# A change to a kernel

A Trainium2 kernel in raw Bass. Each change is traced through the code before it is run; then its result is given, and at the end why.

## The inputs

From the reference program:

~~~python
kernel_name = 'mk_seq_postln_d2_jaxref_r8_69c835'
~~~

The reference program's inputs, by name, type and shape:

~~~text
L0_attn_x: float32 [8, 256, 256]
L0_attn_W_Q: float32 [16, 128, 256]
L0_attn_W_K: float32 [16, 128, 256]
L0_attn_W_V: float32 [16, 128, 256]
L0_attn_W_O: float32 [16, 256, 128]
L0_ffn_gate_w: float32 [256, 32]
L0_ffn_wg: float32 [32, 256, 96]
L0_ffn_wu: float32 [32, 256, 96]
L0_ffn_wd: float32 [32, 96, 256]
L0_ffn_sg: float32 [256, 192]
L0_ffn_su: float32 [256, 192]
L0_ffn_sd: float32 [192, 256]
L1_attn_in_proj_w: float32 [1160, 256]
L1_attn_conv_w: float32 [640, 4]
L1_attn_conv_b: float32 [640]
L1_attn_dt_bias: float32 [8]
L1_attn_A_log: float32 [8]
L1_attn_D: float32 [8]
L1_attn_norm_w: float32 [512]
L1_attn_out_proj_w: float32 [256, 512]
L1_ffn_gate_w: float32 [16, 256]
L1_ffn_expert_up_w: float32 [16, 352, 256]
L1_ffn_expert_down_w: float32 [16, 256, 176]
L1_ffn_shared_up_w: float32 [704, 256]
L1_ffn_shared_down_w: float32 [256, 352]
~~~

## The kernel

This version passes the check below. Parts that the changes do not touch are left out, as marked.

~~~python
from collections import namedtuple
from contextlib import ExitStack
import concourse.bass as bass
from concourse import mybir
F32 = mybir.dt.float32
F32R = mybir.dt.float32r
I32 = mybir.dt.int32
ALU = mybir.AluOpType
ACT = mybir.ActivationFunctionType
AX = mybir.AxisListType
P = 128
BATCH, SEQ, D = 8, 256, 256
# ... lines 13 to 33 left out
L0 = dict(layer=0, experts=32, width=96, shared=192, top=6, rows=32, reuse=3)
L1 = dict(layer=1, experts=16, width=176, shared=352, top=4, groups=4, top_groups=2, rows=16, reuse=11)
LAYERS = L0, L1
for _l in LAYERS:
    _l["lead"] = -(-_l["shared"] // P)
    _l["tiles"] = _l["lead"] + _l["experts"] * _l["width"] // P
    _l["combs"] = _l["experts"] * _l["rows"] // P
E, NH, HP, NS, TAPS = 512, 8, 64, 64, 4
EJ = E // P
CJ = EJ + 1
PT = 2 * SEQ
SSM_EPS = 1e-6
ROW = 3 * P
TOP_BYTES = 32512
IN_JOBS = 10
PART = 256
IN_ITEM = L0["tiles"]
L1_ITEM = IN_ITEM + -(-IN_JOBS // 3)
SPLITS = 8
ITEMS = SPLITS * (GROUPS - 1)
assert L1_ITEM + L1["tiles"] <= ITEMS
LAG = 2
HALF = P // 2
ROUTED_QUADS = range(3)
def tiles_of(f, q):
    return f["lead"] if f is L1 and q in ROUTED_QUADS else f["tiles"]
STEP_LIST = [(f, q, j) for f in LAYERS for q in range(QUADS) for j in range(tiles_of(f, q))]
STEPS = len(STEP_LIST)
def step(s):
    return STEP_LIST[s]
def first_step(f, q):
    return STEP_LIST.index((f, q, 0))
def turn_no(f, q):
    return QUADS if f is L1 else q
def shared(s):
    f, _, j = step(s)
    return j < f["lead"]
def packed(s):
    f, _, j = step(s)
    return f["shared"] % P == HALF and j == f["shared"] // P
def ups(s):
    return sum(not packed(i) for i in range(s + 1))
def rows_of(s):
    return slice(HALF, P) if packed(s) else slice(0, P)
def combed(s):
    return sum(not shared(i) for i in range(s + 1))
def comb_blocks():
    for f in LAYERS:
        for q in range(QUADS):
            for m in range(f["combs"] if tiles_of(f, q) > f["lead"] else 0):
                s0 = first_step(f, q) + f["lead"] + m * f["reuse"]
                yield f, q, m, s0, s0 + f["reuse"] - 1
COMBS = list(comb_blocks())
def comb_block(s):
    f, q, j = step(s)
    return (QUADS * L0["combs"] if f is L1 else q * f["combs"]) + (j - f["lead"]) // f["reuse"]
def comb_landed(k):
    return sum(16 * (P // COMBS[i][0]["rows"]) for i in range(k % 2, k + 1, 2))
NORM0 = None, 1, 10, 19
ROUTED_TILES = QUAD * len(ROUTED_QUADS)
SLOT = L1["experts"]
TOP = L1["top"]
WIDTH = L1["width"]
PIECE = WIDTH // 2
BLOCK = 128
BLOCK_BITS = 7
REGION = ROUTED_TILES * P
BLOCKS = (REGION * TOP + SLOT * (BLOCK - 1)) // BLOCK
SPARE = BLOCKS - REGION * TOP // BLOCK
LAST_ROW = SLOT * REGION + (SPARE - 1) * BLOCK
UP = 2 * WIDTH
BW = DC * UP + 2 * D
ZERO_ROWS = 1280
ZEROED = 3
XS_ROWS = ZERO_ROWS * ZEROED * (GROUPS - 1)
assert LAST_ROW + BLOCK <= XS_ROWS and BLOCKS <= P
XB_RING, BW_RING, OUT_RING = 4, 4, 4
assert XB_RING == PAIRS
assert REGION == 3 * 512 and all(v * 171 >> 9 == v // 3 for v in range((LAST_ROW >> 9) + 1))
def region_of(row):
# ... lines 114 to 130 stand in the diff
NORM3 = [COMBINED[PAIRS_OF * (q + 1) - 1] + 1 for q in ROUTED_QUADS]
STORED = [n + 3 for n in NORM3]
WEIGHED = {0: B0 + 12, 1: B0 + 18, 2: B0 + 24}
# ... lines 134 to 141 stand in the diff
        for g in range(v, w):
            at[g] = n + (g - v) * (m - n) // (w - v)
    return at
SLOTS_AT = {}
for _g, _i in sorted(ticks_of_slots(MARKS).items()):
    for _p, _front in enumerate(FRONT):
        SLOTS_AT.setdefault(_i, []).append((_p, _g - _front))
for _o, _i in sorted(ticks_of_slots(LAST_MARKS).items()):
    SLOTS_AT.setdefault(_i, []).append((PAIRS - 1, _o))
def norm_slot(p, c):
    return -3 if p in (0, PAIRS - 1) else -6 + 2 * c
def norm_slots(p):
    return range(norm_slot(p, 0) - 3, norm_slot(p, 0))
def slots_at(i):
    return [(p, o) for p, o in SLOTS_AT.get(i, ()) if norm_slots(p)[0] <= o < END]
def program(nc, x_rows, x_cols, attn_w, l0_gate, l1_gate, w_all, l1_w, ssm_cols, out_w, out):
    with ExitStack() as ctx:
        def sem(name):
            return ctx.enter_context(nc.semaphore(name))
        def dram(name, shape):
            return nc.dram_tensor(name, shape, F32, kind="Internal").ap()
        def hold(eng, semaphore, count):
            if not isinstance(count, int) or count > 0:
                eng.wait_ge(semaphore, count)
                eng.sem_inc(held, 1)
        held = sem("held")
        def wait(eng, semaphore, count):
            if not isinstance(count, int) or count > 0:
                eng.wait_ge(semaphore, count)
        class Region:
            def __init__(self, at):
                self.at = at
            def __call__(self, name, shape, dt=F32):
                size = 4
                for n in shape[1:]:
                    size *= n
                t = nc.alloc_sbuf_tensor_at(name, shape, dt, offset=self.at)
                self.at += -(-size // 64) * 64
                assert self.at <= nc.sbuf_usable_end, (name, self.at)
                return t
        keep = Region(nc.sbuf_base + 64 - nc.sbuf_base % 64)
        ident = keep("ident", [P, P])
        causal_at = keep.at
        causal = keep("causal", [P, 2 * P])
        x = keep("x", [P, TILES, D])
        xT_at = keep.at
        xT_hi = keep("xT_hi", [P, DC, T], F32R)
        xT_lo = keep("xT_lo", [P, DC, T], F32R)
        stats = keep("stats", [P, TILES, 6])
        mv = keep("mv", [P, TILES, 2])
        var, rstd, rtmp = (keep(n, [P, TILES]) for n in ("var", "rstd", "rtmp"))
        psum = ctx.enter_context(nc.psum_tensor("psum", [P, 8, BANK], F32))
        x_loaded = sem("x_loaded")
        const_ready = sem("const_ready")
        ZEROS, TABLES, SENTINELS = 5, 11, 14
        r = Region(keep.at)
        xT_raw = r("xT_raw", [P, DC, T])
        aw_raw = r("aw_raw", [P, WA])
        aw_hi = r("aw_hi", [P, WA], F32R)
        aw_lo = r("aw_lo", [P, WA], F32R)
        qT_first, kT_first = (r(n, [P, 2, HG, 2, P]) for n in ("qT_first", "kT_first"))
        qT_hi, qT_lo = (r(n, [P, 2, HG, 2, P], F32R) for n in ("qT_hi", "qT_lo"))
        kT_hi, kT_lo = (r(n, [P, 2, HG, 2 * SEQ], F32R) for n in ("kT_hi", "kT_lo"))
        v_hi, v_lo = (r(n, [P, 2, 2, HG * DH], F32R) for n in ("v_hi", "v_lo"))
        v_second = r("v_second", [P, 2, 2, HG * DH])
        s_sb = r("s_sb", [P, 2, 3 * P])
        p_sb = r("p_sb", [P, 3, 3 * P])
        pT_hi, pT_lo = (r(n, [P, 2, 2 * P], F32R) for n in ("pT_hi", "pT_lo"))
        pT_last = r("pT_last", [P, 2, P])
        zT_hi, zT_lo = (r(n, [P, 2, SEQ], F32R) for n in ("zT_hi", "zT_lo"))
        neg_max, row_sum, row_inv = (r(n, [P, 3, 2]) for n in ("neg_max", "row_sum", "row_inv"))
        tokens_loaded = [sem(f"tokens_loaded{i}") for i in range(PAIRS)]
        xT_hi_ready, xT_lo_ready = sem("xT_hi_ready"), sem("xT_lo_ready")
        aw_loaded, aw_split = sem("aw_loaded"), sem("aw_split")
        aw_hi_done = sem("aw_hi_done")
        qkv_ready, qkv_hi, qkv_lo = sem("qkv_ready"), sem("qkv_hi"), sem("qkv_lo")
        s_ready, s_masked = sem("s_ready"), sem("s_masked")
        p_ready, r_ready, p_scaled = sem("p_ready"), sem("r_ready"), sem("p_scaled")
        pT_ready, pT_hi_ready, pT_lo_ready = sem("pT_ready"), sem("pT_hi_ready"), sem("pT_lo_ready")
        z_ready, z_hi_ready, z_lo_ready = sem("z_ready"), sem("z_hi_ready"), sem("z_lo_ready")
# ... lines 222 to 296 left out
        ones, before = tables("ones", [P, P]), tables("before", [P, P])
# ... lines 298 to 312 left out
        os = dram("os", [BLOCKS * BLOCK, D])
# ... lines 314 to 323 left out
        mask_ready, rank_ready, rank_read, placed, rows_known, weighed = (
            sem(n) for n in ("mask_ready", "rank_ready", "rank_read", "placed", "rows_known", "weighed"))
        COUNTS, TURNED_ROWS = len(ROUTED_QUADS) + 1, len(ROUTED_QUADS) + 2
        SUMS = len(ROUTED_QUADS) + 1
        scattered = [sem(f"scattered{q}") for q in ROUTED_QUADS]
# ... lines 329 to 399 left out
        def blocks_stored(eng):
            pairs = -(-BLOCKS // 2)
# ... lines 402 to 405 left out
        def _(sp):
# ... lines 407 to 493 left out
            def decay_load(p, hd):
                g = p * NH + hd
                if hd == 0:
                    sp.wait_ge(rows_stored, 16 * p + 16)
                if g >= DECAY_RING:
                    sp.wait_ge(since_ready, g - DECAY_RING + 1)
                sp.dma_start(decay_all[:, g % DECAY_RING, :], decay_dram[p, hd ^ 1].partition_broadcast(P)).then_inc(decay_loaded[g % DECAY_RING], 16)
            def store(q):
                sp.wait_ge(ln_done[3], q + 1)
                sp.dma_start(out.rearrange("(i p) d -> p i d", p=P)[:, QUAD * q:QUAD * (q + 1), :], x[:, QUAD * q:QUAD * (q + 1), :]).then_inc(stored, 16)
            rows_of = {}
            def first_row_of(n):
                key = n // 8
                if key not in rows_of:
                    if n == 0:
                        sp.wait_ge(rows_known, 1)
                    while len(rows_of) > 1:
                        del rows_of[next(iter(rows_of))]
                    _, rows_of[key] = nc.values_load_multi_w_load_instructions(
                        rows_at[0:1, key * 8:key * 8 + 8], engines=[mybir.EngineType.SP], min_val=0, max_val=LAST_ROW,
                        skip_runtime_bounds_check_because="a sum over all experts of rows that exist, whoever chose what")
                return rows_of[key][n % 8]
            def weights_load(n):
                row = first_row_of(n)
                if n == 0:
                    sp.wait_ge(down_done, BREAK)
                wait(sp, b_down_done, n - BW_RING + 1)
                sp.dma_start(bw[:, n % BW_RING, 0:BW], l1_w[bass.ds(region_of(row), 1)].rearrange("a p w -> p (a w)")).then_inc(bw_loaded[n % BW_RING], 16)
            def rows_load(n):
                row = first_row_of(n)
                if n == 0:
                    for q in ROUTED_QUADS:
                        sp.wait_ge(scattered[q], 16 * QUAD_ROWS)
                wait(sp, xb_turned, n - XB_RING + 1)
                sp.dma_start(xb[:, n % XB_RING, :], xs[bass.ds(row, BLOCK)]).then_inc(tokens_loaded[n % XB_RING], 16)
            def block_store(n):
                i, pair = n % 2, n // 2
                if i == 0 and n < BLOCKS - 1:
                    return
                a = n - i
                sp.wait_ge(b_copied, n + 1)
                sp.dma_start(os[a * BLOCK:(n + 1) * BLOCK].rearrange("(i p) d -> p i d", p=P),
                             b_out[:, 2 * (pair % 2):2 * (pair % 2) + i + 1, :]).then_inc(b_stored[pair % 2], 16)
            gu_load(0)
            gu_load(1)
            for i, t in enumerate(TICKS):
                s = t.gate
                if t.block is not None:
                    n = t.block
                    if n + XB_RING < BLOCKS:
                        rows_load(n + XB_RING)
                    if n + BW_RING - 1 < BLOCKS:
                        weights_load(n + BW_RING - 1)
                    if n >= 1:
                        block_store(n - 1)
                if i == K0 - 1:
                    block_store(BLOCKS - 1)
                if s is not None:
                    if s + 2 < STEPS:
                        gu_load(s + 2)
                    d_load(s)
                    for q in range(QUADS):
                        if q and s == NORM0[q] + 13 or q == 0 and s == 0:
                            comb_store(L0, q)
                    if s == 3:
                        sp.dma_start(cols[:], ssm_cols).then_inc(cols_loaded, 16)
                        sp.dma_start(ow_raw[:], out_w).then_inc(cols_loaded, 16)
                for p, o in slots_at(i):
                    for k in range(IN_JOBS):
                        if o == (k if k < JOB_G else 16 + 4 * (k - JOB_G)) - 2:
                            in_load(p, k)
                    if o == 5:
                        later_move(p)
                    if o == 7:
                        rows_store(p)
                    for hd in range(NH):
                        if o == 9 + (2 * hd if hd >= DECAY_RING else 0):
                            decay_load(p, hd)
                    if o == 51 and p not in ROUTED_QUADS:
                        comb_store(L1, p)
# ... lines 574 to 580 stand in the diff
                    for n in range(XB_RING):
                        rows_load(n)
                for q in ROUTED_QUADS:
                    if i == STORED[q]:
                        store(q)
            store(QUADS - 1)
            sp.wait_ge(stored, 16 * QUADS)
        @block.gpsimd
        def _(pool):
            pool.memset(ident[:], 0.0).then_inc(const_ready, 1)
            pool.memset(causal[:], 0.0).then_inc(const_ready, 1)
            pool.wait_ge(const_ready, 2)
            pool.affine_select(out=ident[:], in_=ident[:], compare_op=ALU.not_equal, fill=1.0, base=0,
                               pattern=[[-1, P]], channel_multiplier=1).then_inc(const_ready, 1)
            pool.affine_select(out=causal[:, P:2 * P], in_=causal[:, P:2 * P], compare_op=ALU.is_ge, fill=MASKED,
                               base=0, pattern=[[-1, P]], channel_multiplier=1).then_inc(const_ready, 1)
            pool.memset(zeros[:], 0.0).then_inc(const_ready, 1)
            def low_part(g, part):
                pool.wait_ge(aw_hi_done, 4 * g + part + 1)
                w = slice(part * WK, (part + 1) * WK)
                pool.tensor_tensor(aw_lo[:, w], aw_raw[:, w], aw_hi[:, w].bitcast(F32), ALU.subtract).then_inc(aw_split, 1)
            def split_low(g, k):
                pool.wait_ge(split_hi, SPLITS * g + k + 1)
                pool.tensor_tensor(split_stage[:, k % 2, :, 1, :], raw_stage[:, k % 2, :].rearrange("p (j w) -> p j w", j=3),
                                   split_stage[:, k % 2, :, 0, :].bitcast(F32), ALU.subtract).then_inc(split_lo, 1)
            def group(g):
                split_low(g, 0)
                low_part(g, 3)
                for k in range(1, 5):
                    split_low(g, k)
                low_part(g + 1, 0)
                split_low(g, 5)
                low_part(g + 1, 1)
                low_part(g + 1, 2)
                split_low(g, 6)
                split_low(g, 7)
            for part in range(3):
                low_part(0, part)
            pool.memset(prefix[:], 0.0).then_inc(const_ready, 1)
            pool.memset(ones[:], 1.0).then_inc(const_ready, 1)
            pool.wait_ge(const_ready, TABLES - 4)
            pool.affine_select(out=before[:], in_=ones[:], compare_op=ALU.is_gt, fill=0.0, base=0,
                               pattern=[[1, P]], channel_multiplier=-1).then_inc(const_ready, 1)
            pool.iota(region_start[:], pattern=[[REGION, SLOT]], base=1, channel_multiplier=0,
                      allow_small_or_imprecise_dtypes=True).then_inc(const_ready, 1)
            pool.iota(block_no[:], pattern=[[0, 1]], base=0, channel_multiplier=1, allow_small_or_imprecise_dtypes=True).then_inc(const_ready, 1)
            pool.iota(block_row[:], pattern=[[0, 1]], base=0, channel_multiplier=BLOCK, allow_small_or_imprecise_dtypes=True).then_inc(const_ready, 1)
            group(0)
            with pool.Fori(1, GROUPS - 1) as g:
                group(g)
            low_part(GROUPS - 1, 3)
            for i in range(2):
                pool.memset(choices[i][:], SENTINEL).then_inc(const_ready, 1)
            pool.memset(group_choice[:], SENTINEL).then_inc(const_ready, 1)
            pool.wait_ge(gate_loaded, 2 * 16)
            for i in range(2):
                pool.tensor_copy(gate_w[i]["hi"][:], gate_w[i]["raw"][:]).then_inc(gate_hi_done, 1)
                pool.wait_ge(gate_hi_done, i + 1)
                pool.tensor_tensor(gate_w[i]["lo"][:], gate_w[i]["raw"][:], gate_w[i]["hi"][:].bitcast(F32), ALU.subtract).then_inc(gate_split, 1)
            def combine(s):
                pool.wait_ge(t_ready, s + 1)
                pool.wait_ge(comb_loaded[comb_block(s) % 2], comb_landed(comb_block(s)))
                pool.tensor_tensor(act_sb[:, s % 2, :], act_sb[:, s % 2, :], comb[:, comb_block(s) % 2, :], ALU.mult).then_inc(comb_done, 1)
            def ssm_constants():
                pool.wait_ge(o_added, LAST_OUT)
                for b in range(2):
                    pool.memset(start_row[:, b, 1, :], 0.0)
                    for i in (0, 2):
                        pool.tensor_copy(start_row[:, b, i, :], ident[:])
                pool.memset(ones_col[:], 1.0).then_inc(start_ready, 1)
            def out_low():
                pool.wait_ge(ow_hi_done, 1)
                pool.tensor_tensor(ow_lo[:], ow_raw[:], ow_hi[:].bitcast(F32), ALU.subtract).then_inc(ow_split, 1)
            def mixes(p, hd):
                g = NH * p + hd
                pool.wait_ge(since_ready, g + 1)
                pool.wait_ge(gram_copied, 2 * p + 2)
                pool.tensor_tensor(mix[:, g % MIXES], mix[:, g % MIXES], gram[:], ALU.mult).then_inc(mix_ready, 1)
            def square_add(p, j):
                pool.wait_ge(square_ready, EJ * p + j + 1)
# ... lines 661 to 669 left out
            def gather(u):
                if u == 0:
                    blocks_stored(pool)
                    pool.wait_ge(weighed, len(ROUTED_QUADS))
# ... lines 674 to 678 left out
            for i, t in enumerate(TICKS):
                if t.gate is not None and t.gate < BREAK and not shared(t.gate):
                    combine(t.gate)
                for q in ROUTED_QUADS:
                    for v in range(QUAD_ROWS):
                        if i == SCATTERED[q][v]:
# ... lines 685 to 699 left out
        def _(act):
# ... lines 701 to 865 left out
            for i, t in enumerate(TICKS):
                if t.block == 0:
                    act.wait_ge(down_done, BREAK)
# ... lines 869 to 871 left out
                if t.block is not None:
                    n = t.block
                    if n + 2 < BLOCKS:
                        block_turned(n + 2)
                    if n + 1 < BLOCKS:
                        block_gate(n + 1)
                    block_copy(n)
                if t.gate == BREAK:
                    act.wait_ge(b_down_done, BLOCKS)
# ... lines 881 to 897 left out
                for p, o in slots_at(i):
# ... lines 899 to 924 left out
                    if o == 44:
                        gate_logits_copy(L1, p)
                    if o == 47:
                        gate_score(L1, p)
        @block.vector
        def _(dve):
# ... lines 931 to 1010 left out
            def gate_choose(f, q):
# ... lines 1012 to 1025 left out
                if f is L1 and q in ROUTED_QUADS:
# ... lines 1027 to 1033 left out
                    dve.wait_ge(mask_ready, q + 1)
                    chained(dve.tensor_tensor(weight[:, :, 0:e], mask[:, tiles, :], score[:, :, 0:e], ALU.mult))
                else:
                    to = comb_tok[:, :, 0:e]
                    chained(dve.tensor_scalar(weight[:, :, 0:e], chosen[:, :, 0:e], TAKEN, None, ALU.is_equal))
                    chained(dve.tensor_tensor(weight[:, :, 0:e], weight[:, :, 0:e], score[:, :, 0:e], ALU.mult))
                chained(dve.tensor_reduce(row_stat[:], weight[:, :, 0:e], AX.X, ALU.add))
                chained(dve.tensor_scalar(row_stat[:], row_stat[:], 1e-20, None, ALU.add))
                chained(dve.reciprocal(row_stat[:], row_stat[:]))
                wait(dve, combT_ready, turn_no(f, q))
                dve.tensor_tensor(to, weight[:, :, 0:e], per_row(row_stat[:]).to_broadcast([P, QUAD, e]), ALU.mult).then_inc(comb_ready, 1)
            def gate_copy(f, q):
                n, e = turn_no(f, q), f["experts"]
                dve.wait_ge(combT_ready, n + 1)
                wait(dve, comb_stored, 16 * n)
                dve.tensor_copy(combT[0:e, :], psum[0:e, gate_banks(f["layer"])[2], :]).then_inc(combT_copied, 1)
            def group(g, next_group, norm):
                for i, jobs, more_jobs, u_s, u_t, u_v, u_o in attn_schedule(next_group):
                    if u_s is not None:
                        u = u_s
                        if u >= 2:
                            dve.wait_ge(p_ready, g * UNITS + u - 1)
                        hold(dve, s_ready, g * UNITS + u + 1)
                        dve.tensor_tensor_reduce(s_sb[:, u % 2, 0:P], psum[:, S_BANK + u % 2, 0:P], causal[:, P:2 * P], -SCALE, 3e38,
                                                 ALU.add, ALU.min, neg_max[:, u % 3, 0:1])
                        dve.tensor_tensor_reduce(s_sb[:, u % 2, P:3 * P], psum[:, S_BANK + u % 2, P:3 * P], causal[:], -SCALE, 3e38,
                                                 ALU.add, ALU.min, neg_max[:, u % 3, 1:2]).then_inc(s_masked, 1)
                    if 0 <= i - 1 < UNITS:
                        u = i - 1
                        dve.wait_ge(p_ready, g * UNITS + u + 1)
                        dve.reciprocal(row_inv[:, u % 3, :], row_sum[:, u % 3, :]).then_inc(r_ready, 1)
                        dve.wait_ge(r_ready, g * UNITS + u + 1)
                        dve.tensor_scalar(p_sb[:, u % 3, 0:P], p_sb[:, u % 3, 0:P], row_inv[:, u % 3, 0:1], None, ALU.mult)
                        dve.tensor_scalar(p_sb[:, u % 3, P:3 * P], p_sb[:, u % 3, P:3 * P], row_inv[:, u % 3, 1:2], None,
                                          ALU.mult).then_inc(p_scaled, 1)
                    for bp, j in jobs:
                        qkv_low(g, bp, j)
                    if u_t is not None:
                        u = u_t
                        dve.wait_ge(pT_hi_ready, g * UNITS + u + 1)
                        dve.tensor_tensor(pT_lo[:, u % 2, :], psum[:, PT_BANK, 0:2 * P], pT_hi[:, u % 2, :].bitcast(F32),
                                          ALU.subtract).then_inc(pT_lo_ready, 1)
                    if u_v is not None:
                        u = u_v
                        dve.wait_ge(z_hi_ready, g * UNITS + u + 1)
                        dve.tensor_tensor(zT_lo[:, u % 2, :], psum[:, Z_BANK, 0:SEQ], zT_hi[:, u % 2, :].bitcast(F32),
                                          ALU.subtract).then_inc(z_lo_ready, 1)
                    for bp, j in more_jobs:
                        qkv_low(g, bp, j)
                    if u_o is not None and unit(u_o)[1] == HG - 1:
                        bp, _, b = unit(u_o)
                        dve.wait_ge(o_ready, g * (2 * PAIRS) + 2 * bp + b + 1)
                        two = x[:, 4 * bp + 2 * b:4 * bp + 2 * b + 2, :]
                        dve.tensor_tensor(two, psum[:, O_BANK + b, :].rearrange("p (i d) -> p i d", i=2), two, ALU.add).then_inc(o_added, 1)
                    if norm and i == 8:
                        ln_stats(0, o_added, (GROUPS - 1) * 2 * PAIRS + 2)
                    if norm and i == 9:
                        ln_root(0)
                    if norm and i == 10:
                        ln_rows(0, 0)
                    if norm and i == 14:
                        for c in range(DC):
                            ln_low(0, 0, c)
                    if norm and i == 17:
                        gate_read(L0, 0)
                    if norm and i == 18:
                        gate_choose(L0, 0)
                    if norm and i == 19:
                        gate_copy(L0, 0)
            tokens_low(0)
            for j in range(JOBS):
                qkv_low(0, 0, j)
                if j < PAIRS - 1:
                    tokens_low(j + 1)
            dve.wait_ge(const_ready, 4)
            dve.wait_ge(x_loaded, 16)
            group(0, True, False)
            with dve.Fori(1, GROUPS - 1) as g:
                group(g, True, False)
            group(GROUPS - 1, False, True)
            def rows_placed(q):
                tiles = slice(QUAD * q, QUAD * (q + 1))
                of = place[:, tiles, :]
                dve.wait_ge(rank_ready, q + 1)
                dve.tensor_tensor(of, psum[:, D_BANK, RANK_AT:RANK_AT + QUAD * SLOT].rearrange("p (i e) -> p i e", e=SLOT),
                                  region_start[:].rearrange("p (a e) -> p a e", a=1).to_broadcast([P, QUAD, SLOT]), ALU.add).then_inc(rank_read, 1)
                dve.wait_ge(rank_read, q + 1)
                chained(dve.tensor_tensor(of, of, mask[:, tiles, :], ALU.mult))
                for u in range(QUAD * q, QUAD * (q + 1)):
                    last = dve.max(places[:, u, :], place[:, u, :])
                chained(last)
                dve.tensor_scalar(row_of[:, tiles, 0:TOP], places[:, tiles, 0:TOP], -1.0, None, ALU.add).then_inc(placed, 1)
            def table():
                bank = psum[:, D_BANK, :]
                dve.wait_ge(rank_ready, COUNTS)
                chained(dve.tensor_scalar(count_i[:], bank[:, COUNT_AT:COUNT_AT + SLOT], float(BLOCK - 1), None, ALU.add))
                chained(dve.tensor_scalar(blocks_i[:], count_i[:], BLOCK_BITS, None, ALU.logical_shift_right))
                chained(dve.tensor_copy(blocks_f[:], blocks_i[:]))
                chained(dve.tensor_tensor_scan(blocks_sum[:], ones[:, 0:SLOT], blocks_f[:], 0.0, ALU.mult, ALU.add))
                chained(dve.tensor_tensor(jump[:], blocks_sum[:], blocks_f[:], ALU.subtract))
                chained(dve.scalar_tensor_tensor(shift[:], jump[:], float(BLOCK), region_start[:], ALU.mult, ALU.subtract))
                chained(dve.tensor_scalar(jump[:], blocks_f[:], -float(BLOCK), float(REGION), ALU.mult, ALU.add))
                chained(dve.scalar_tensor_tensor(jump[:], blocks_sum[:], block_no[:, 0:1], jump[:], ALU.is_le, ALU.mult))
                chained(dve.tensor_reduce(first_row[:], jump[:], AX.X, ALU.add))
                dve.tensor_tensor(first_row[:], first_row[:], block_row[:], ALU.add).then_inc(placed, 1)
            def rows_read():
                dve.wait_ge(rank_ready, TURNED_ROWS)
                dve.tensor_copy(rows_at[:], psum[0:1, D_BANK, ROWS_AT:ROWS_AT + P]).then_inc(rows_known, 1)
            def rows_back(q):
                tiles = slice(QUAD * q, QUAD * (q + 1))
                of = place[:, tiles, :]
                chained(dve.scalar_tensor_tensor(of, of, 1.0, shift[:].rearrange("p (a e) -> p a e", a=1).to_broadcast([P, QUAD, SLOT]), ALU.add, ALU.add))
                chained(dve.tensor_tensor(of, of, mask[:, tiles, :], ALU.mult))
                for u in range(QUAD * q, QUAD * (q + 1)):
                    last = dve.max(places[:, u, :], place[:, u, :])
                chained(last)
                dve.tensor_scalar(back_of[:, tiles, 0:TOP], places[:, tiles, 0:TOP], -1.0, None, ALU.add)
            def weights_of(q):
                tiles = slice(QUAD * q, QUAD * (q + 1))
                for i in range(QUAD):
                    u = QUAD * q + i
                    last = dve.tensor_tensor(hits[:, i], place[:, u, :].rearrange("p (a e) -> p a e", a=1).to_broadcast([P, TOP, SLOT]),
                                             per_row(places[:, u, 0:TOP]).to_broadcast([P, TOP, SLOT]), ALU.is_equal)
                chained(last)
                for i in range(QUAD):
                    u = QUAD * q + i
                    last = dve.tensor_tensor(hits[:, i], hits[:, i], share[:, u, :].rearrange("p (a e) -> p a e", a=1).to_broadcast([P, TOP, SLOT]), ALU.mult)
                chained(last)
                dve.tensor_reduce(mix_of[:, tiles, 0:TOP], hits[:], AX.X, ALU.add).then_inc(weighed, 1)
                dve.wait_ge(weighed, q + 1)
            def combine_rows(u):
                tile, ks = unit_rows(u)
                to = x[:, tile, :]
                dve.wait_ge(og_loaded[u % UNITS_IN], 32 * (u // UNITS_IN + 1))
                for j, k in enumerate(ks):
                    ins = dve.scalar_tensor_tensor(to, og[:, u % UNITS_IN, j * D:(j + 1) * D], mix_of[:, tile, k:k + 1], to, ALU.mult, ALU.add)
                    if j == 0:
                        chained(ins)
                ins.then_inc(combined, 1)
                dve.wait_ge(combined, u + 1)
            def block_act(n):
                h = slice(0, PIECE)
                dve.wait_ge(b_gated_ready, n + 1)
                wait(dve, b_down_done, n - 1)
                dve.tensor_tensor(b_act[h, n % 2, :], psum[h, gu_bank(n), 2 * BLOCK:4 * BLOCK], b_gated[h, n % 2, :], ALU.mult).then_inc(bt_ready, 1)
            def combine(s):
                if s == BREAK + L1["lead"]:
                    dve.wait_ge(comb_done, combed(BREAK))
                dve.wait_ge(t_ready, s + 1)
                dve.wait_ge(comb_loaded[comb_block(s) % 2], comb_landed(comb_block(s)))
                dve.tensor_tensor(act_sb[:, s % 2, :], act_sb[:, s % 2, :], comb[:, comb_block(s) % 2, :], ALU.mult).then_inc(comb_done, 1)
            def activate(s):
                if not packed(s):
                    dve.wait_ge(u_ready, ups(s))
                dve.wait_ge(gated_ready, s + 1)
                wait(dve, act_lo_ready, s - 1)
                r = rows_of(s)
                dve.tensor_tensor(act_sb[r, s % 2, :], psum[r, G_BANK if packed(s) else U_BANK, :], gated[r, s % 2, :], ALU.mult).then_inc(t_ready, 1)
            def low_half(s):
                dve.wait_ge(act_hi_ready, s + 1)
                wait(dve, down_done, s - 1)
                r = rows_of(s)
                dve.tensor_tensor(act_lo[r, s % 2, :], act_sb[r, s % 2, :], act_hi[r, s % 2, :].bitcast(F32), ALU.subtract).then_inc(act_lo_ready, 1)
            def add_down(s):
                f, q, _ = step(s)
                dve.wait_ge(down_done, s + 1)
                if f is L1 and q in ROUTED_QUADS:
                    dve.wait_ge(scattered[q], 16 * QUAD_ROWS)
                for b in range(2):
                    two = x[:, QUAD * q + 2 * b:QUAD * q + 2 * b + 2, :]
                    dve.tensor_tensor(two, psum[:, Y_BANK + b, :].rearrange("p (i d) -> p i d", i=2), two, ALU.add).then_inc(y_added, 1)
            def out_scale():
                dve.wait_ge(cols_loaded, 2 * 16)
                for j in range(EJ):
                    dve.tensor_scalar(ow_raw[:, j, :], ow_raw[:, j, :], norm_col(j), None, ALU.mult).then_inc(ow_scaled, 1)
            def steps_dt(p):
                dve.wait_ge(proj_ready, IN_JOBS * p + JOB_DT + 1)
                wait(dve, dtT_ready, p)
# ... lines 1212 to 1275 left out
            for i, t in enumerate(TICKS):
                if t.block == 0:
                    add_down(BREAK - 1)
                    block_act(0)
                if t.block is not None and t.block + 1 < BLOCKS:
                    block_act(t.block + 1)
                if t.gate == BREAK:
                    dve.wait_ge(b_down_done, BLOCKS)
                if t.gate is not None:
                    activate(t.gate)
                    if t.gate >= BREAK and not shared(t.gate):
# ... lines 1287 to 1289 left out
                if t.down is not None and t.down != BREAK - 1 and (t.down + 1 == STEPS or step(t.down + 1)[2] == 0):
# ... lines 1291 to 1315 left out
                for q in ROUTED_QUADS:
# ... lines 1317 to 1321 left out
                for p, o in slots_at(i):
# ... lines 1323 to 1336 left out
                    if o == 46:
                        gate_read(L1, p)
                        gate_groups(L1)
                    if o == 48:
                        gate_choose(L1, p)
                    if o == 50:
                        if p in ROUTED_QUADS:
                            rows_placed(p)
                        else:
                            gate_copy(L1, p)
                    if p == ROUTED_QUADS[-1]:
# ... lines 1348 to 1381 left out
                for q in ROUTED_QUADS:
# ... lines 1383 to 1393 left out
        def _(pe):
# ... lines 1395 to 1480 left out
            def rank(q):
# ... lines 1482 to 1485 left out
                chain(to, ((ones[:], prefix[:, u, :]), (before[:], mask[:, u, :]))).then_inc(rank_ready, 1)
            def count():
                pe.matmul(psum[:, D_BANK, COUNT_AT:COUNT_AT + SLOT], ones[:], prefix[:, ROUTED_TILES, :], start=True, stop=True) \
                    .then_inc(rank_ready, 1)
            def rows_turn():
                pe.wait_ge(placed, SUMS)
                pe.transpose(psum[0:1, D_BANK, ROWS_AT:ROWS_AT + P], first_row[:], ident[:]).then_inc(rank_ready, 1)
# ... lines 1493 to 1651 left out
            for i, t in enumerate(TICKS):
                if t.block == 0:
                    pe.wait_ge(gated_ready, BREAK)
                    pe.wait_ge(t_ready, BREAK)
                    pe.wait_ge(y_added, 2 * (QUADS + len(ROUTED_QUADS)))
# ... lines 1657 to 1659 left out
                if t.block is not None:
                    n = t.block
                    if n + 2 < BLOCKS:
                        block_turn(n + 2)
                    if n + 1 < BLOCKS:
                        block_gate_up(n + 1)
                    block_down(n)
                if t.gate == BREAK:
                    pe.wait_ge(xbT_ready, BLOCKS)
                    pe.wait_ge(bt_ready, BLOCKS)
                if t.gate is not None:
                    gate_up(t.gate)
                if t.down == BREAK:
                    pe.wait_ge(b_copied, BLOCKS)
# ... lines 1674 to 1688 left out
                for p, o in slots_at(i):
# ... lines 1690 to 1754 left out
                    if o == 43:
                        gate_logits(L1, p)
                    if o == 45:
                        gate_logits_turn(L1, p)
                    if o == 49:
                        pe.wait_ge(logit_read, QUADS + p + 1)
                        if p in ROUTED_QUADS:
                            rank(p)
                        else:
                            gate_turn(L1, p)
                    if o == 49 and p == ROUTED_QUADS[-1]:
                        count()
                    if o == 52 and p == ROUTED_QUADS[-1]:
                        rows_turn()
def lay_out(inputs):
# ... lines 1770 to 1804 left out
    w, s = L1["width"], L1["shared"]
    l1_all = hidden_tiles(np.concatenate([sh[:, :s], cols(up[:, :, :w])], 1),
                        np.concatenate([sh[:, s:], cols(up[:, :, w:])], 1),
                        np.concatenate([a["L1_ffn_shared_down_w"].T, a["L1_ffn_expert_down_w"].transpose(0, 2, 1).reshape(-1, D)], 0), L1)
# ... lines 1809 to 1820 left out
    pad = np.zeros((ITEMS - L1_ITEM - L1["tiles"], P, 3 * PART), pw.dtype)
# ... lines 1822 to 1841 left out
~~~

## The check

Each version is built for the chip and then run in the instruction-level simulator with its race detector on. The run must end, and the outputs must be finite and agree with the reference within bounds. A version can fail by a data race, a semaphore race, a deadlock, NaN or inf, wrong values, a read of memory that it has not written, or a refusal by the build. The simulator fills memory that was never written with NaN and refuses most reads of bytes that still belong to an earlier tile. The race detector takes semaphore waits and drains, with what follows from them, as order. Queue order serves between TensorE's matmuls and transposes, except in the row-tile case below; on another engine it does not order a compute instruction's write after an earlier compute instruction's read, whatever the distance. It also counts as data races, when nothing orders them, two engines on one PSUM bank and 32-partition quadrant, reads included; two matmuls from different row tiles of one tiling mode into one bank and quadrant; and two Pool instructions in which different Q7 cores both read or both write the same 16 partitions, the cores being counted from each operand's start partition. A wait on an engine's compute instruction covers its earlier compute instructions. Most reads of SBUF or PSUM bytes last written under another tensor's name are refused, padding included.

## Change 1, to the kernel above

~~~diff
--- before.py
+++ after.py
@@ -114,17 +114,19 @@
     return ((row >> 9) * 171) >> 9
 Tick = namedtuple("Tick", "gate high down block")
 BREAK = first_step(L1, len(ROUTED_QUADS))
-PAUSES = 4
+HOLD, PAUSES = 3, 6
+HELD = first_step(L1, ROUTED_QUADS[-1])
 def dense_ticks(a, b):
     at = lambda s: s if a <= s < b else None
     return [Tick(at(s), at(s - 1), at(s - LAG), None) for s in range(a, b + LAG)]
-TICKS = dense_ticks(0, BREAK) + [Tick(None, None, None, None)] * PAUSES + [Tick(None, None, None, n) for n in range(BLOCKS)] \
+IDLE = Tick(None, None, None, None)
+TICKS = dense_ticks(0, HELD) + [IDLE] * HOLD + dense_ticks(HELD, BREAK) + [IDLE] * PAUSES + [Tick(None, None, None, n) for n in range(BLOCKS)] \
     + dense_ticks(BREAK, STEPS)
-B0 = BREAK + LAG + PAUSES
+B0 = LAG + HOLD + BREAK + LAG + PAUSES
 K0 = B0 + BLOCKS
 QUAD_ROWS = QUAD * TOP
 PAIRS_OF = QUAD_ROWS // 2
-SCATTERED = {0: [74 + v for v in range(QUAD_ROWS)], 1: [94 + v for v in range(QUAD_ROWS)], 2: [BREAK - 2 + v // 3 for v in range(QUAD_ROWS)]}
+SCATTERED = {0: [74 + v for v in range(QUAD_ROWS)], 1: [98 + v for v in range(QUAD_ROWS)], 2: [B0 - 7 + v // 3 for v in range(QUAD_ROWS)]}
 UNITS_IN = 4
 UNITS_OUT = PAIRS_OF * len(ROUTED_QUADS)
 COMBINED = [K0 + 2 + 3 * u // 4 for u in range(UNITS_OUT)]
@@ -134,8 +136,8 @@
 PAIR_SLOTS = 32
 END = 54
 FRONT = tuple(PAIR_SLOTS * p for p in range(PAIRS - 1))
-MARKS = (-6, 28), (0, 33), (23, 54), (55, 80), (64, 85), (114, 110), (119, 112)
-LAST_MARKS = (-9, 106), (-3, 109), (0, 112), (12, B0), (END, B0 + 55)
+MARKS = (-6, 28), (0, 33), (23, 54), (55, 80), (64, 85), (96, 105), (107, 115), (119, 121)
+LAST_MARKS = (-9, 107), (-3, 111), (0, 113), (20, B0), (END, B0 + 50)
 def ticks_of_slots(marks):
     at = {}
     for (v, n), (w, m) in zip(marks, marks[1:]):
@@ -574,7 +576,7 @@
                 for k, (f, _, m, s0, _) in enumerate(COMBS):
                     if s == s0 - 2:
                         comb_load(k)
-                if i == BREAK + LAG:
+                if i == B0 - PAUSES:
                     for n in range(BW_RING - 1):
                         weights_load(n)
                 if i == B0 - 1:
~~~

### Trace

1. The hunks, in order.
- Hunk 1 adds `HOLD, PAUSES = 3, 6`, `HELD` and `IDLE`. It splits the dense ticks at `HELD`, moves `B0` and `K0`, and moves `SCATTERED[1]` and `SCATTERED[2]`. This touches the issue position on every engine and the waits on `scattered`, `placed` and `down_done`.
- Hunk 2 replaces `MARKS` after (64,85) and all of `LAST_MARKS`. This moves the slots of pairs 1, 2 and 3, with their PSUM banks (`D_BANK` among them), `rank_ready` and `rows_known`.
- Hunk 3 moves the first three `weights_load` calls from `BREAK + LAG` to `B0 - PAUSES`. This touches `bw`, `bw_loaded` and `rows_known`.
- No tensor, shape or instruction is new, so no space sum or operand check arises.

2. Constants. L0 has lead 2 and tiles 2 + 24 = 26, so four quads take 104 steps. L1 has lead 3 and 3 + 22 = 25 tiles. Its three routed quads take 3 steps each, so `BREAK` = 113, `HELD` = 110 and `STEPS` = 138. `BLOCKS` = (6144 + 2032) // 128 = 63.

3. Does `B0` match the list?
- `dense_ticks(0, 110)` gives ticks 0..111, and the hold takes 112..114.
- `dense_ticks(110, 113)` gives 115..119, and the pauses take 120..125.
- The first block is therefore tick 126. `B0` = 2+3+113+2+6 = 126, and `K0` = 189. The indices agree.

4. Does the split lose or repeat a step?
- Tick 110 has gate None, high 109, down 108. Tick 111 has down 109.
- Tick 115 has gate 110, with high and down None. Tick 117 has down 110, and tick 119 has down 112.
- Every step appears once per role, in order. `gu_load(s + 2)` and `d_load(s)` sit under `s is not None`, so idle ticks skip nothing.
- `comb_load` fires at `s == s0 - 2`. The only L1 comb blocks belong to quad 3, the first with s0 = 116 and s = 114, which is after `K0`. Nothing is missed.

5. `add_down` at the new boundary. The condition `t.down != BREAK - 1 and (... step(t.down + 1)[2] == 0)` holds for down 106 (tick 108) and 109 (tick 111). Step 112 is still taken by `if t.block == 0: add_down(BREAK - 1)`. The `y_added` total of 2 * (4 + 3) = 14 awaited by PE is unchanged.

6. Scatter of quad 1. `add_down(109)` in tick 111 executes `dve.wait_ge(scattered[q], 16 * QUAD_ROWS)`, while `SCATTERED[1]` is now 98..113. Before, it ended at 109, ahead of tick 111. Can Pool reach tick 113 while DVE is held in tick 111?
- Pool's `combine` is limited to unshared gates below `BREAK`. These end at step 103, so ticks 104..113 give none.
- Pool's slot work in ticks 111 and 112 is for pair 2 at o = 39 and 40 (g=103: 105+70//11 = 111; g=104: 112) and for pair 3 at o = -3, -2 and -1.
- `mixes` needs `since_ready` of the heads. `square_add` needs the gated squares. The z jobs load by `16 + 4 * (k - JOB_G) - 2`, so that work points to slots well below 39.
- Pair 3 cannot have heads before its `decay_load` at o = 9.
- The slot lines of Pool are left out, so the last `square_add` slot is not visible. The printed lines show no cycle, but a former margin is gone.

7. Scatter of the other quads.
- `rows_placed(1)` is at g = 82: 85 + 18*20//32 = 96, before 98.
- `rows_placed(2)` is at g = 114: 115 + 7*6//12 = 118. `SCATTERED[2]` runs from 119 to 126-7+5 = 124, and `add_down(112)` waits at tick 126.
- Both producers precede their consumers. `x` is changed by `add_down` only after the full count, the count at which the Trainium skill's DMA page says all data has landed. The DMA reads are closed by that wait.

8. Does `gate_up(110)` meet its normalised tokens?
- Gate 110 is in tick 115. Slot 42 of pair 2 is g = 106: 105 + 100//11 = 114. Slot 43 is tick 115.
- PE runs `gate_logits(L1, p)` at o = 43, which needs the same `xT`. If DVE makes the low part by o = 42, it precedes `activate(110)`.
- If instead the low part stood at o = 43, `activate(110)` would be queued before it in tick 115 and could close a cycle through PE.
- The DVE slot lines 1323 to 1336 are left out, so this stays open. The mark (107, 115) places slot 43 exactly on gate 110 and slot 42 before it, so the hold covers everything up to slot 42.

9. The first norm of pair 3. `norm_slots(3)` is -6..-4. Ticks are -6: 107+12//6 = 109, -5: 109, -4: 110, -3: 111. Its input, `add_down(103)`, is in tick 105. Pair 2's early slots (g = 55..63) keep their ticks. The input exists.

10. Overlap of pairs 2 and 3.
- Pair 2 slots 49, 50, 51, 52, 53 fall in ticks 118, 118, 119, 119, 120.
- Pair 3 slots 8, 9, 10, 11, 12 fall in 118, 118, 119, 120, 120. Formerly slot 53 of pair 2 was in tick 111, before slot 0 of pair 3 in 112.
- `rank`, `count` and `rows_turn` write `D_BANK`; `rows_placed`, `table` and `rows_read` read it. A pair 3 matmul into that bank meanwhile would be a PSUM conflict unless a wait orders it.
- The printed reads are guarded against their own writes: `rank_ready` counts, `rank_read`, and `pe.wait_ge(placed, SUMS)`. Which bank pair 3 uses at slots 8..12 is in left-out lines. No conflict follows from printed lines.

11. Does `rows_turn` close a cycle? It is at o = 52, tick 119, and waits for `placed` = 4, whose last increment is `table()`. `table()` waits only for `rank_ready` = 4, given by `count()` at o = 49, tick 118. Queue positions run forward.

12. First weights.
- SP at tick 120 waits for `rows_known` and `down_done` 113. Step 112 is down in tick 119.
- `rows_read` must stand in a pair 2 slot no later than 53, tick 120, if it is a slot action. SP has issued all slots of tick 120 first, since the weight loads follow the slot loop, so DVE has its loads up to that tick.
- 120 is `B0 - 6`, and the old 115 was `B0 - 4`, both equal to `B0 - PAUSES`. The margin after slot 53 shrinks from four ticks to none, but the order holds.
- `rows_load` at tick 125 waits for all scatters, the last issued by Pool in tick 124. No printed line makes Pool's ticks up to 124 need SP's work after 125.

13. The tail. `COMBINED`, `WEIGHED`, `NORM3` and `STORED` derive from `B0` or `K0` and move with them. Pair 3 slot 53 is at 126 + 33*50//34 = 174, and slot 51 (`comb_store(L1, 3)`) is at 171. `comb_load` for L1 comes at gate 114, tick 190. The order holds.

14. Weighing. The tick arithmetic is consistent. Three margins are thin: DVE's wait in tick 111 on scatters issued in tick 113, gate 110 directly behind slot 42, and the shared use of `D_BANK` near tick 118. The riskiest access is the `x` update of quad 1 beside its late scatters, closed by `dve.wait_ge(scattered[q], 16 * QUAD_ROWS)`. The forecast is a pass. A deadlock from the first two margins is the next likeliest, and a `D_BANK` conflict follows.

Verdict before the run: it passes the check (chance of passing: 68 in 100).

### Result

The version failed with a data race.

~~~text
PsumBankConflict: PSUM bank conflict (core 0): DVE READ(psum) and the earlier PE WRITE(psum) both use PSUM bank 7, partitions 0-31, and nothing orders them: the earlier instruction is PE instruction #7115 and engine DVE is only synchronized with PE instructions through #7114.
Prior Instruction I-16600 :  PE Matmult out=[dt.float32@psum_set+3840:[[4096, 128], [1, 16]]] in=[dt.float32@prefix_150_set+192:[[208, 128], [1, 16]], dt.float32@ones_145_set:[[128, 128], [1, 128]]] start_tensor_calc=True stop_tensor_calc=True tile_size=(128, 128) tile_position=(0, 0)  update:S[rank_ready]++1
Current Instruction I-9208 : DVE TensorTensor wait:S[rank_ready]>=3 out=[dt.float32@place_152_set+128:[[192, 128], [1, 64]]] in=[dt.float32@psum_set+3712:[[4096, 128], [1, 64]], dt.float32@region_start_147_set:[[16, 128], [0, 4], [1, 16]]] op=AluOpType.add  update:S[rank_read]++1
~~~

## Trying a fix

The DVE instruction reads `psum_set+3712`, bank 7, 64 columns, after `rank_ready>=3`: `rows_placed(2)`. The PE write at `psum_set+3840`, same bank, reads `prefix_150_set+192` (tile 12 of 16 columns): `count()`, instruction #7115, right behind `rank(2)`, #7114. Waiting for `q + 1` = 3 covers only #7114. Before the change slot 49 of pair 2 stood at 85+49*25//50 = 109 and slot 50 at 110, where `activate(110)` first waited on `u_ready` from `gate_up(110)`, queued behind `count()`. The mark `(107, 115), (119, 121)` puts both slots in tick 118, so that cover is gone. The repair can order `rows_placed(2)` behind `count()`. Its own wait, raised to `COUNTS` = 4, does so whatever the marks. Quads 0 and 1 have no count; `table()` and `rows_read()` already wait for 4 and 5.

~~~diff
--- before.py
+++ after.py
@@ -1117,5 +1117,5 @@
                 tiles = slice(QUAD * q, QUAD * (q + 1))
                 of = place[:, tiles, :]
-                dve.wait_ge(rank_ready, q + 1)
+                dve.wait_ge(rank_ready, COUNTS if q == ROUTED_QUADS[-1] else q + 1)
                 dve.tensor_tensor(of, psum[:, D_BANK, RANK_AT:RANK_AT + QUAD * SLOT].rearrange("p (i e) -> p i e", e=SLOT),
                                   region_start[:].rearrange("p (a e) -> p a e", a=1).to_broadcast([P, QUAD, SLOT]), ALU.add).then_inc(rank_read, 1)
~~~

`count()` has no wait of its own and directly follows `rank(2)` in slot 49, so the fourth increment arrives without help from DVE and no cycle forms. The fifth, from `rows_turn()`, still waits for `placed`, which `table()` raises later. The remaining risk is another use of bank 7 by pair 3, whose slots 8 to 12 now overlap pair 2's last slots in left-out lines. The other thin margins may also show only now. A pass is the likelier outcome. Chance of passing: 77 in 100.

The patched version passed the check.

The passing run bears out the cause: with `rows_placed(2)` behind `count()`, no further conflict shows, pair 3's overlapping slots included. It tells nothing of a real chip, since the patched version was not run on one. The patch cures the fault and keeps every mark and tick of the change. It gives up only the overlap of that read with one matmul. Parting slots 49 and 50 by new marks would restore order only by accident.

## Why change 1 failed

The deciding rule is in the check, and the Trainium skill's PSUM page agrees: two engines on one bank and quadrant at once raise `PSUM_COLLISION`, disjoint columns included, and colliding reads return wrong data. Before the change a wait meant for another purpose, that of `activate(110)`, gave the order: it stood in the tick of slot 50, ahead of the slot's own work. That `gate_up(110)` raises the `u_ready` count it waits for stands in left-out lines, so this part is inferred from the names and the ticks. On a real chip the read could return wrong data whenever the two overlap (not run).

The trace in hindsight. Step 10 went wrong. It stated "The printed reads are guarded against their own writes: `rank_ready` counts", and looked for danger only in pair 3's matmuls. It assumed that guarding a read against the write it consumes is enough, though PSUM conflicts go by bank and quadrant. Its closing sentence, "No conflict follows from printed lines", was therefore false.

The facts were already on the page. Step 7 put `rows_placed(2)` in tick 118, and step 11 put `count()` in tick 118. Comparing both with their ticks under the old marks would have shown the lost protection.

Step 14 ranked a `D_BANK` conflict last, and step 10 had sought it in the wrong pair. The thin margins of steps 6 and 8 stand unchanged in the patched version, so they are no fault under this check.

To carry over. When a change moves schedule slots, recompute for each PSUM access, read or write, which accesses of another engine to the same bank and quadrant, reads included, its own waits leave unordered. Check whether an unrelated wait that used to order such a pair still stands in between.
